# A change to a kernel

A Trainium2 kernel in raw Bass. Each change is traced through the code before it is run; then its result is given, and at the end why.

## The inputs

The reference program's inputs, by name, type and shape:

~~~text
L0_attn_resid: float32 [4, 1024, 256]
L0_attn_norm_w: float32 [256]
L0_attn_skip_w: float32 [512, 256]
L0_attn_in_w: float32 [512, 256]
L0_attn_conv_w: float32 [512, 4]
L0_attn_conv_b: float32 [512]
L0_attn_wd1: float32 [128, 512]
L0_attn_wd2: float32 [512, 128]
L0_attn_wd2_b: float32 [512]
L0_attn_wB: float32 [16, 512]
L0_attn_wC: float32 [16, 512]
L0_attn_A_log: float32 [512, 16]
L0_attn_W_D: float32 [512]
L0_attn_out_w: float32 [256, 512]
L0_ffn_Wr: float32 [256, 8]
L0_ffn_W1: float32 [8, 256, 512]
L0_ffn_V1: float32 [8, 256, 512]
L0_ffn_W2: float32 [8, 512, 256]
~~~

## The kernel

This version passes the check below. Parts that the changes do not touch are left out, as marked.

~~~python
import concourse.bass as bass
from concourse import mybir
from contextlib import ExitStack
F32 = mybir.dt.float32
I32 = mybir.dt.int32
ALU = mybir.AluOpType
ACT = mybir.ActivationFunctionType
AX = mybir.AxisListType
P = 128
BATCH, SEQ, D = 4, 1024, 256
E, N, R, TAPS = 512, 16, 128, 4
EXPERTS, FF, TOPK = 8, 512, 2
EPS = 1e-5
TOKENS = BATCH * SEQ
KD, KE = D // P, E // P
CH = 256
SUB = CH // P
CHUNKS = TOKENS // CH
CPB = SEQ // CH
TT = TOKENS // P
JT = TOKENS * TOPK // P + EXPERTS
GROUPS = ((0, SUB), (SUB, TT))
STAT_VAR, STAT_RMS, STAT_LN = (1, 19), (9, 27), (18, 36)
STAT_LOGITS, STAT_MASK, STAT_END = 39, 58, 76
# ... lines 25 to 36 stand in the diff
    1: [2, 2, 5, 10, 17],
    14: [2, 2, 4, 11, 16],
    15: [2, 2, 5, 9, 13],
    "other": [2, 2, 4, 11, 13],
}
F_PLACES = {
    0: [1, 3, 4, 6, 8, 9, 11, 13, 13, 15, 16, 17, 20, 21, 21, 23, 25, 27],
    1: [1, 4, 6, 6, 9, 12, 13, 14, 16, 17, 19, 20, 21, 23, 24, 25, 31],
    14: [1, 5, 8, 10, 10, 13, 13, 14, 16, 16, 19, 20, 21, 22, 23, 25, 26, 28],
    15: [1, 4, 8, 9, 15, 16, 18, 21, 23, 24, 25, 26, 27, 29],
    "other": [0, 1, 7, 8, 10, 11, 13, 14, 15, 16, 20, 21, 22, 22, 24, 27, 28, 31],
}
# ... lines 49 to 58 stand in the diff
def pieces(c):
    at = [[] for _ in range(2 * N)]
    def put(table, kinds, chunk):
        for place, kind in zip(table.get(c, table["other"]), kinds):
            at[place].append((kind + (chunk,)) if len(kind) > 1 else (kind[0], 0, chunk))
    if c >= 1:
        put(O_PLACES, O_PIECES, c - 1)
    if c + 1 < CHUNKS:
        put(B_PLACES, B_PIECES, c + 1)
    places = F_PLACES.get(c, F_PLACES["other"])
    if c == 0:
        work = [("R", i) for i in range(TT // 2 + 2)]
    elif c == 1:
        work = [("D", i) for i in range(TT // 2)] + [("FB", -1)]
    elif c < LAST_FFN:
        first = TPC * (c - FIRST_FFN)
        work = [(kind, first + k) for k in range(TPC) for kind in ("FA", "FB", "FC")]
    elif c == LAST_FFN:
        work = [("FA", JT), ("FC", JT)] + [("S", t) for t in range(len(places) - 2)]
    else:
        work = [("S", t) for t in range(TT - SUB - len(places), TT - SUB)]
    assert len(work) == len(places)
    for place, piece in zip(places, work):
        at[place].append(piece)
    if c == CHUNKS - 1:
        for q, place in enumerate(LAST_GATE):
            at[place].append(("O2", q, c))
    if c == 0:
        for place, kind in zip(RA_PLACES, ("RA", "RC", "RD", "RP", "RB", "RE")):
            at[place].append((kind,))
    return at
def prologue():
# ... lines 91 to 101 stand in the diff
def ahead(t):
    return [0, 1] if t == 0 else [t + 1] if t < TT - SUB else []
def banks_of(piece):
    kind = piece[0]
    if kind == "B2":
        return ["G"] if piece[1] == 0 else ["V"]
    if kind == "O3":
        return ["H"] if piece[1] == 0 else ["V"]
    if kind == "FA":
        return (["H"] if piece[1] < JT else []) + (["G"] if piece[1] > 0 else [])
    if kind == "FB":
        return (["V"] if piece[1] >= 0 else []) + (["X"] if piece[1] + 1 < JT else [])
    if kind == "FC":
# ... lines 115 to 121 stand in the diff
    begins = {}
    uses, count = {}, {"H": 0, "V": 0, "X": 0, "G": 0}
    def walk(piece):
        for b in banks_of(piece):
            uses[b, piece] = count[b]
            count[b] += 1
    for piece in order:
# ... lines 129 to 131 left out
        for place in pieces(c):
            for piece in place:
                walk(piece)
    for piece in epilogue():
        walk(piece)
    return uses, begins
def mamba_moe(nc, x, norm_w, skip_wT, in_wT, conv_w, conv_b, wd1T, wd2T, wd2_b, wBCT, A_log, W_D, out_wT,
              Wr, W1, V1, W2, ident, tri, cst, out):
    USES, BEGINS = count_uses()
    ctx = ExitStack()
    with ctx:
        def sb(name, shape, dt=F32):
            return ctx.enter_context(nc.sbuf_tensor(name, shape, dt))
        def sem(name):
            return ctx.enter_context(nc.semaphore(name))
# ... lines 147 to 152 stand in the diff
        v1 = sb("v1", [P, EXPERTS * WE])
        w2 = sb("w2", [P, EXPERTS * WE])
        inw = sb("inw", [P, KD, E])
        skw = sb("skw", [P, KD, E])
        wd1 = sb("wd1", [P, KE, R])
        wd2 = sb("wd2", [P, E])
        wbc = sb("wbc", [P, KE, 2 * N])
        outw = sb("outw", [P, KE, D])
# ... lines 161 to 167 left out
        idn = sb("idn", [P, P])
# ... lines 169 to 183 left out
        xch = sb("xch", [P, 2, SUB, D])
        rnT = sb("rnT", [P, 2, KD, CH])
        xin = sb("xin", [P, KE, TAPS - 1 + CH])
        xc = sb("xc", [P, KE, CH])
        tap = sb("tap", [P, 2, CH])
        tqB = sb("tqB", [P, 2, CH])
# ... lines 190 to 203 stand in the diff
        th = sb("th", [P, FF])
        g1 = sb("g1", [P, FF])
# ... lines 206 to 217 stand in the diff
        ld_small = sem("ld_small")
        ld_late = sem("ld_late")
        ld_x = [sem(f"ld_x{i}") for i in range(4)]
        bst = sem("bst")
# ... lines 222 to 230 left out
        full = {b: sem("full_" + b) for b in "HVXG"}
        free = {b: sem("free_" + b) for b in "HVXG"}
# ... lines 233 to 238 left out
        x2r = sem("x2r")
        dtr = sem("dtr")
        spx = sem("spx")
        dlt = sem("dlt")
        uu = sem("uu")
        tqo = sem("tqo")
# ... lines 245 to 252 stand in the diff
        s_hT = sem("s_hT")
        s_acc = sem("s_acc")
        xn_r = sem("xn_r")
# ... lines 256 to 270 left out
        def at_least(eng, s, value):
            if value > 0:
                eng.wait_ge(s, value)
        def wait_full(eng, b, piece):
            at_least(eng, full[b], USES[b, piece] + 1)
        def wait_free(eng, b, piece):
            at_least(eng, free[b], USES[b, piece])
        def wait_taken(eng, b, piece):
            at_least(eng, free[b], USES[b, piece] + 1)
        def gate_place(q, c):
            return tqB[:, :, :] if q == 1 and c == CHUNKS - 1 else tqO[:, :, :]
        def add_delta(eng, ops, c):
            eng.wait_ge(spx, 6 * c + 6)
            wait_taken(eng, "V", ("B4", 0, c))
            ops.tensor_tensor(delta[:, c % 2, :, :], delta[:, c % 2, :, :], y1[:, :, :], ALU.add).then_inc(dlt, 1)
# ... lines 286 to 292 stand in the diff
            ops.tensor_tensor(y1[:, 2 * q:2 * q + 2, :], y1[:, 2 * q:2 * q + 2, :], gate_place(q, c),
                              ALU.mult).then_inc(gate, 1)
        FIRST_LOADS, SMALL_LOADS, LATE_LOADS = 5, 7, 5
# ... lines 296 to 298 left out
        def _(sp):
            def load_quarter(t):
                sp.dma_start(xall[:, t:t + 8, :], x_rows[t * P:(t + 8) * P, :].rearrange("(t p) d -> p t d", p=P)).then_inc(ld_x[t // 8], 16)
            def load_chunk(c):
                if c >= 2:
                    wait_full(sp, "G", ("B1", 0, c - 2))
                sp.dma_start(xch[:, c % 2, :, :], x_rows[c * CH:(c + 1) * CH, :].rearrange("(s p) d -> p s d", p=P)).then_inc(ld_xch[c % 2], 16)
            def load_tile(j):
                if j >= 2:
                    wait_full(sp, "X", ("FB", j - 3))
                sp.dma_start(tok[:, j % 2, :], xbuf[j * P:(j + 1) * P, :]).then_inc(ld_xs[j % 2], 16)
            def load_sum(t):
                i = t % 2
                at_least(sp, o_out[i], 16 * (t // 2))
                sp.dma_start(sbuf_x[i], x_rows[t * P:(t + 1) * P, :]).then_inc(ld_s[i], 16)
# ... lines 314 to 323 stand in the diff
                    t = SUB * c + s
                    if c < CHUNKS - 1:
                        sp.dma_start(mbuf[t * P:(t + 1) * P, :], mst[:, s, :]).then_inc(m_out[s], 16)
                elif kind == "R" and piece[1] < 8:
                    sp.wait_ge(zero_set, 2)
                    a0, a1 = piece[1] * JT // 8, (piece[1] + 1) * JT // 8
                    sp.dma_start(xbuf.rearrange("(p a) d -> p a d", p=P)[:, a0:a1, :],
                                 gT[:, 0:D].unsqueeze(1).to_broadcast([P, a1 - a0, D])).then_inc(zeroed, 16)
                elif kind == "D" and piece[1] == TT // 2 - 1:
                    sp.wait_ge(xn_r, 2 * TT)
                    sp.dma_start(w1[:, :].rearrange("p (e k f) -> p e k f", e=EXPERTS, k=KD), W1.rearrange("e (k p) f -> p e k f", p=P)).then_inc(ld_w, 16)
                elif kind == "RE":
                    sp.wait_ge(stat, STAT_END)
                    sp.dma_start(v1[:, :].rearrange("p (e k f) -> p e k f", e=EXPERTS, k=KD), V1.rearrange("e (k p) f -> p e k f", p=P)).then_inc(ld_w, 16)
                    sp.dma_start(w2[:, :].rearrange("p (e k f) -> p e k f", e=EXPERTS, k=FF // P), W2.rearrange("e (k p) f -> p e k f", p=P)).then_inc(ld_w, 16)
                elif kind == "FB" and piece[1] == -1:
                    for i in range(RING):
                        sp.wait_ge(disp[i], 16 * 2 * TT // RING)
                    load_tile(0)
                    load_tile(1)
                elif kind == "FA" and piece[1] + 2 < JT:
                    load_tile(piece[1] + 2)
                elif kind == "FC" and piece[1] > 0:
                    j = piece[1] - 1
                    wait_taken(sp, "X", piece)
                    sp.dma_start(ybuf[j * P:(j + 1) * P, :], tok[:, 2 + j % 2, :]).then_inc(y_out[j % 2], 16)
                elif kind == "LD":
                    load_sum(TT - 1)
                elif kind == "S":
                    t = piece[1]
                    if t == 0:
                        for k in range(2):
                            sp.wait_ge(y_out[k], 16 * JT // 2)
                    for tn in ahead(t):
                        load_sum(tn)
                    sp.wait_ge(sums, 3 * (t + 1))
                    sp.dma_start(out_rows[t * P:(t + 1) * P, :], sbuf_m[t % 2]).then_inc(o_out[t % 2], 16)
# ... lines 361 to 369 left out
            ):
                for dst, src in loads:
                    sp.dma_start(dst, src).then_inc(done, 16)
            for t in range(0, TT, 8):
                load_quarter(t)
            for dst, src in [(wrt[:, :, :], Wr.rearrange("(k p) e -> p k e", p=P)),
                             (outw[:, :, :], out_wT.rearrange("(k p) d -> p k d", p=P)),
                             (skw[:, :, :], skip_wT.rearrange("(k p) e -> p k e", p=P)),
                             (trim, tri), (csts, cst)]:
                sp.dma_start(dst, src).then_inc(ld_late, 16)
# ... lines 380 to 388 stand in the diff
                sp.wait_ge(o_out[i], 16 * TT // 2)
                sp.wait_ge(m_out[i], 16 * (CHUNKS - 1))
                sp.wait_ge(y_out[i], 16 * JT // 2)
        @block.scalar
        def _(act):
            act.dma_start(idn[:, :], ident).then_inc(ld_first, 16)
# ... lines 395 to 402 left out
            act.wait_ge(ld_first, 16 * FIRST_LOADS)
            def exps(u):
                c, n = divmod(u, N)
# ... lines 406 to 420 stand in the diff
                    c = piece[2]
                    act.wait_ge(ld_xch[c % 2], 16 * (c // 2 + 1))
                    for s in range(SUB):
                        t = SUB * c + s
                        nc.scalar.activation(xch[:, c % 2, s, :], xch[:, c % 2, s, :], ACT.Identity,
                                             bias=nm2[:, t:t + 1], scale=s2[:, t:t + 1]).then_inc(z_done, 1)
                    wait_full(act, "G", piece)
                    if c >= 2:
                        wait_full(act, "G", ("O2", 1, c - 2))
                    for k in range(KD):
                        ins = nc.scalar.activation(rnT[:, c % 2, k, :], bank["G"][:, k * CH:(k + 1) * CH], ACT.Identity,
                                                   scale=nw[:, k:k + 1])
                    ins.then_inc(free["G"], 1)
                elif kind == "B2":
# ... lines 435 to 437 left out
                    if q == 0:
# ... lines 439 to 442 left out
                        else:
                            src = xin[:, :, CH:CH + TAPS - 1]
                        nc.scalar.activation(xin[:, :, 0:TAPS - 1], src, ACT.Copy).then_inc(halo, 1)
                    act.wait_ge(halo, c + 1)
                    wait_full(act, b, piece)
                    nc.scalar.activation(xin[:, 2 * q:2 * q + 2, TAPS - 1:], bank[b][:, :].rearrange("p (k t) -> p k t", k=2),
                                         ACT.Copy).then_inc(free[b], 1)
                elif kind == "X2":
# ... lines 451 to 464 stand in the diff
                                         ACT.Copy).then_inc(free["G"], 1)
                elif kind == "B4":
                    c = piece[2]
                    if c >= 1:
                        at_least(act, dlt, c)
                    if c >= 2:
                        wait_full(act, "V", ("O3", 1, c - 2))
                        act.wait_ge(uu, c - 1)
                    for q, b in enumerate("HV"):
                        wait_full(act, b, piece)
                        for i in range(2):
# ... lines 476 to 478 left out
                            ins = nc.scalar.activation(delta[:, c % 2, e, :], bank[b][:, i * CH:(i + 1) * CH], ACT.Relu,
                                                       bias=db[:, e:e + 1])
                        ins.then_inc(free[b], 1)
                elif kind == "SP":
                    c = piece[2]
                    act.wait_ge(spx, 6 * c + 4)
                    nc.scalar.activation(y1[:, :, :], y1[:, :, :], ACT.Exp, scale=-1.0).then_inc(spx, 1)
                    act.wait_ge(spx, 6 * c + 5)
# ... lines 487 to 497 stand in the diff
                    if c < CHUNKS - 1:
                        at_least(act, gate, 2 * c + q)
# ... lines 500 to 505 stand in the diff
                    s, c = piece[1], piece[2]
                    b = "HV"[s]
                    t = SUB * c + s
                    wait_full(act, b, piece)
                    at_least(act, m_out[s], 16 * c)
                    nc.scalar.activation(mst[:, s, :], bank[b][:, 0:D], ACT.Identity, bias=nmr[:, t:t + 1]).then_inc(free[b], 1)
                elif kind == "R":
                    i = piece[1]
                    if i < TT // 2:
                        if i >= 2:
                            wait_full(act, "V", ("R", i - 1))
                        for t in (2 * i, 2 * i + 1):
                            nc.scalar.activation(tok[:, t % 4, :], xall[:, t, :], ACT.Identity, bias=nmr[:, t:t + 1],
                                                 scale=rstd[:, t:t + 1]).then_inc(xn_r, 1)
                    if 1 <= i <= TT // 2:
                        for k, t in enumerate((2 * i - 2, 2 * i - 1)):
                            wait_full(act, "HV"[k], piece)
                            at_least(act, lgt, t - 1)
                            nc.scalar.activation(xT[:, k, :, :], bank["HV"[k]][:, 0:D].rearrange("p (k t) -> p k t", k=KD),
                                                 ACT.Copy).then_inc(free["HV"[k]], 1)
# ... lines 526 to 528 left out
                elif kind == "D":
                    for t in (2 * piece[1], 2 * piece[1] + 1):
# ... lines 531 to 534 left out
                        nc.scalar.activation(ring[t % RING], xall[:, t, :], ACT.Identity, bias=nmr[:, t:t + 1],
                                             scale=rstd[:, t:t + 1]).then_inc(xn_r, 1)
# ... lines 537 to 546 left out
                elif kind == "FB":
                    j = piece[1]
                    if j + 1 < JT:
# ... lines 550 to 552 left out
                        nc.scalar.activation(xT[:, (j + 1) % 2, :, :], bank["X"][:, 0:D].rearrange("p (k t) -> p k t", k=KD),
                                             ACT.Copy).then_inc(free["X"], 1)
                    if j >= 0:
                        wait_full(act, "V", piece)
                        nc.scalar.activation(vs[:, :], bank["V"][:, :], ACT.Copy).then_inc(free["V"], 1)
                elif kind == "FC" and piece[1] > 0:
# ... lines 559 to 564 left out
                    nc.scalar.activation(tok[:, 2 + j % 2, :], bank["X"][:, 0:D], ACT.Copy).then_inc(free["X"], 1)
            for piece in prologue():
                if piece == ("X2", 0, 0):
                    act.wait_ge(ld_small, 16 * SMALL_LOADS)
                    nc.scalar.activation(Am[:, :, :], Am[:, :, :], ACT.Exp).then_inc(aprep, 1)
                if piece == ("ST",):
                    roots(1)
                do(piece)
            act.wait_ge(wprep, 5)
            exps(0)
# ... lines 575 to 583 stand in the diff
        @block.gpsimd
        def _(pool):
            nc.gpsimd.memset(gT[:, :], 0.0).then_inc(zero_set, 1)
            nc.gpsimd.memset(edge[:, :, :], 0.0).then_inc(zero_set, 1)
            pool.wait_ge(ld_small, 16 * SMALL_LOADS)
            for w, k in ((wd1[:, :, :], 0.5), (wbc[:, :, 0:N], 0.25), (wbc[:, :, N:2 * N], 0.5), (WD[:, :], 0.5)):
                nc.gpsimd.tensor_scalar(w, w, k, 1.0, ALU.mult, ALU.mult).then_inc(wprep, 1)
            pool.wait_ge(aprep, 1)
# ... lines 592 to 603 stand in the diff
                    nc.gpsimd.indirect_dma_start(
                        out=gbuf[t % 2][:, k * D:(k + 1) * D], out_offset=None, in_=ybuf,
                        in_offset=bass.IndirectOffsetOnAxis(ap=sl[:, t:t + 1], axis=0)).then_inc(gat[t % 2], 16)
            def do(piece):
                kind = piece[0]
                if kind == "R" and piece[1] == 2:
                    pool.wait_ge(ld_late, 16 * LATE_LOADS)
                    nc.gpsimd.tensor_scalar(outw[:, :, :], outw[:, :, :], 0.5, 1.0, ALU.mult, ALU.mult).then_inc(wprep, 1)
                elif kind == "CV" and piece[2] not in DVE_CONV:
                    e, c = piece[1], piece[2]
# ... lines 614 to 620 stand in the diff
                                                       ALU.mult, ALU.mult if w else ALU.add)
                    product(xc[:, e, :], 0, cb[:, e:e + 1]).then_inc(cvs, 1)
                    product(tap[:, 0, :], 1, 1.0).then_inc(cvs, 1)
                    product(tap[:, 1, :], 2, 1.0).then_inc(cvs, 1)
                    pool.wait_ge(cvs, first + 3)
                    nc.gpsimd.tensor_tensor(xc[:, e, :], xc[:, e, :], tap[:, 0, :], ALU.add).then_inc(cvs, 1)
                    pool.wait_ge(cvs, first + 4)
                    product(tap[:, 0, :], 3, 1.0).then_inc(cvs, 1)
                    nc.gpsimd.tensor_tensor(xc[:, e, :], xc[:, e, :], tap[:, 1, :], ALU.add).then_inc(cvs, 1)
                    pool.wait_ge(cvs, first + 6)
                    nc.gpsimd.tensor_tensor(xc[:, e, :], xc[:, e, :], tap[:, 0, :], ALU.add).then_inc(conv, 1)
                    pool.wait_ge(conv, KE * c + e + 1)
# ... lines 633 to 668 left out
            for c in range(CHUNKS):
                at = pieces(c)
                for n in range(N):
# ... lines 672 to 674 left out
                    for piece in at[2 * n]:
                        do(piece)
                    pool.wait_ge(s_scan, 4 * u + 4)
                    nc.gpsimd.tensor_copy(carry[:, n, :], hb[:, u % 2, :, CH - 1]).then_inc(s_cc, 1)
                    for piece in at[2 * n + 1]:
                        do(piece)
            for piece in epilogue():
                do(piece)
# ... lines 683 to 699 stand in the diff
                    at_least(pe, s_acc, 2 * (u - 1) + s + 1)
                    for e in range(KE):
                        mm = pe.transpose(hps[s][:, e * P:(e + 1) * P], hb[:, u % 2, e, s * P:(s + 1) * P], idn[:, :])
                    mm.then_inc(s_hT, 1)
            def do(piece):
                kind = piece[0]
                if kind == "B1":
                    c = piece[2]
                    wait_free(pe, "G", piece)
                    for s in range(SUB):
                        pe.wait_ge(z_done, SUB * c + s + 1)
                        for k in range(KD):
                            mm = pe.transpose(bank["G"][:, k * CH + s * P:k * CH + (s + 1) * P],
                                              xch[:, c % 2, s, k * P:(k + 1) * P], idn[:, :])
                    mm.then_inc(full["G"], 1)
                elif kind == "B2" or kind == "O2":
# ... lines 716 to 719 left out
                    wait_taken(pe, "G", ("B1", 0, c))
                    for i in range(2):
                        e = 2 * q + i
                        for k in range(KD):
                            mm = pe.matmul(bank[b][:, i * CH:(i + 1) * CH], w[:, k, e * P:(e + 1) * P],
                                           rnT[:, c % 2, k, :], start=(k == 0), stop=(k == KD - 1))
                    mm.then_inc(full[b], 1)
                elif kind == "B3":
                    c = piece[2]
                    wait_free(pe, "G", piece)
                    pe.wait_ge(x2r, 2 * c + 2)
# ... lines 731 to 734 left out
                    for s in range(SUB):
                        for k in range(KE):
                            mm = pe.matmul(bank["G"][:, CH + s * 2 * N:CH + (s + 1) * 2 * N], x2[:, c % 2, k, s * P:(s + 1) * P],
                                           wbc[:, k, :], start=(k == 0), stop=(k == KE - 1))
                    mm.then_inc(full["G"], 1)
                elif kind == "B4":
                    c = piece[2]
                    wait_taken(pe, "G", ("B3", 0, c))
                    for q, b in enumerate("HV"):
                        wait_free(pe, b, piece)
                        for i in range(2):
                            e = 2 * q + i
                            mm = pe.matmul(bank[b][:, i * CH:(i + 1) * CH], wd2[:, e * P:(e + 1) * P], dtT[:, :],
                                           start=True, stop=True)
# ... lines 749 to 760 stand in the diff
                    for q, b in enumerate("HV"):
                        wait_free(pe, b, piece)
                        for s in range(SUB):
                            for i in range(2):
                                e = 2 * q + i
                                mm = pe.transpose(bank[b][:, i * CH + s * P:i * CH + (s + 1) * P],
                                                  yac[:, c % 2, s, e * P:(e + 1) * P], idn[:, :])
                        mm.then_inc(full[b], 1)
                elif kind == "O3":
# ... lines 770 to 775 left out
                    for k in range(KE):
                        mm = pe.matmul(bank[b][:, 0:D], y1[:, k, s * P:(s + 1) * P], outw[:, k, :],
                                       start=(k == 0), stop=(k == KE - 1))
                    mm.then_inc(full[b], 1)
                elif kind == "R":
# ... lines 781 to 783 left out
                    if i >= 2:
                        for k, t in enumerate((2 * i - 4, 2 * i - 3)):
                            wait_taken(pe, "HV"[k], ("R", i - 1))
                            for kd in range(KD):
                                mm = pe.matmul(bank["X"][:, t * EXPERTS:(t + 1) * EXPERTS], xT[:, k, kd, :], wrt[:, kd, :],
                                               start=(kd == 0), stop=(kd == KD - 1))
                            mm.then_inc(lgt, 1)
                    if 1 <= i <= TT // 2:
                        for k, t in enumerate((2 * i - 2, 2 * i - 1)):
                            wait_free(pe, "HV"[k], piece)
                            pe.wait_ge(xn_r, t + 1)
                            for kd in range(KD):
                                mm = pe.transpose(bank["HV"[k]][:, kd * P:(kd + 1) * P], tok[:, t % 4, kd * P:(kd + 1) * P], idn[:, :])
# ... lines 797 to 803 left out
                elif kind == "FA":
                    j = piece[1]
                    if j < JT:
# ... lines 807 to 812 left out
                        for k in range(KD):
                            mm = pe.matmul(bank["H"][:, :], xT[:, j % 2, k, :], w1[:, bass.ds(col + k * FF, FF)],
                                           start=(k == 0), stop=(k == KD - 1))
                        mm.then_inc(full["H"], 1)
                    if j > 0:
                        wait_free(pe, "G", piece)
                        pe.wait_ge(s_g, j)
                        for k in range(FF // P):
                            mm = pe.transpose(bank["G"][:, k * P:(k + 1) * P], vs[:, k * P:(k + 1) * P], idn[:, :])
                        mm.then_inc(full["G"], 1)
                elif kind == "FB":
                    j = piece[1]
                    if j + 1 < JT:
# ... lines 826 to 829 left out
                        for k in range(KD):
                            mm = pe.transpose(bank["X"][:, k * P:(k + 1) * P], tok[:, (j + 1) % 2, k * P:(k + 1) * P], idn[:, :])
                        mm.then_inc(full["X"], 1)
                    if j >= 0:
                        wait_free(pe, "V", piece)
                        for k in range(KD):
                            mm = pe.matmul(bank["V"][:, :], xT[:, j % 2, k, :], v1[:, bass.ds(columns[j] + k * FF, FF)],
                                           start=(k == 0), stop=(k == KD - 1))
                        mm.then_inc(full["V"], 1)
                elif kind == "FC" and piece[1] > 0:
                    j = piece[1] - 1
                    wait_taken(pe, "G", ("FA", j + 1))
                    wait_free(pe, "X", piece)
                    for k in range(FF // P):
                        mm = pe.matmul(bank["X"][:, 0:D], gT[:, k * P:(k + 1) * P], w2[:, bass.ds(columns[j] + k * D, D)],
                                       start=(k == 0), stop=(k == FF // P - 1))
                    mm.then_inc(full["X"], 1)
            columns = {}
            for piece in prologue():
                do(piece)
            for c in range(CHUNKS):
# ... lines 851 to 857 stand in the diff
                        turn_states(u - 1)
                    for piece in at[2 * n + 1]:
                        do(piece)
            turn_states(N * CHUNKS - 1)
            for piece in epilogue():
                do(piece)
        @block.vector
        def _(dve):
# ... lines 866 to 872 left out
            def statistics(g):
# ... lines 874 to 896 left out
                link(v.tensor_tensor(r, r, var, ALU.mult))
# ... lines 898 to 901 left out
                link(v.tensor_tensor(s, s, rs, ALU.mult))
                link(v.scalar_tensor_tensor(out=nmr[:, t0:t1], in0=mean, scalar=-1.0, in1=rs, op0=ALU.mult, op1=ALU.mult))
                link(v.scalar_tensor_tensor(out=nm2[:, t0:t1], in0=mean, scalar=-1.0, in1=s, op0=ALU.mult, op1=ALU.mult))
# ... lines 905 to 920 stand in the diff
                if n == 0 and c >= 2:
                    wait_full(dve, "V", ("O1", 0, c - 2))
                for s in range(SUB):
                    dve.wait_ge(s_hT, 2 * u + s + 1)
                    at_least(dve, s_acc, 2 * (u - 1) + s + 1)
                    scale = BC[:, c % 2, s, N + n:N + n + 1]
# ... lines 927 to 968 left out
            def router_counts():
# ... lines 970 to 972 left out
                v.tensor_copy(tot, bank["V"][:, 0:TT * EXPERTS].rearrange("p (t e) -> p t e", t=TT)).then_inc(free["V"], 1)
# ... lines 974 to 985 left out
                v.tensor_tensor(slot, inc, bank["H"][:, 0:TT * EXPERTS].rearrange("p (t e) -> p t e", t=TT), ALU.add).then_inc(free["H"], 1)
                wait_taken(dve, "H", ("RP",))
            def router_slots():
# ... lines 989 to 1001 left out
                link(v.tensor_scalar(fl, fl, float(EXPERTS - 1), float(WE), ALU.min, ALU.mult))
                link(v.tensor_copy(te[:, :], fl))
                assert done[0] == STAT_END, done
            def do(piece):
                kind = piece[0]
                if kind == "CV" and piece[2] in DVE_CONV:
# ... lines 1008 to 1015 stand in the diff
                    for w in range(1, TAPS):
                        dve.wait_ge(cvd, first + w)
                        v.scalar_tensor_tensor(out=xc[:, e, :], in0=xin[:, e, w:w + CH], scalar=cw[:, e, w:w + 1],
                                               in1=xc[:, e, :], op0=ALU.mult, op1=ALU.add).then_inc(cvd if w < TAPS - 1 else conv, 1)
                elif kind == "X2":
                    q, c = piece[1], piece[2]
                    dve.wait_ge(tqb, 2 * c + q + 1)
                    if q == 0 and c >= 2:
                        dve.wait_ge(uu, c - 1)
                    v.scalar_tensor_tensor(out=x2[:, c % 2, 2 * q:2 * q + 2, :], in0=tqB[:, :, :], scalar=1.0,
                                           in1=xc[:, 2 * q:2 * q + 2, :], op0=ALU.add, op1=ALU.mult).then_inc(x2r, 1)
                elif kind == "O1":
# ... lines 1028 to 1030 left out
                    if c >= 1:
                        wait_full(dve, "V", ("O3", 1, c - 1))
                    dve.wait_ge(dlt, min(c + 2, CHUNKS))
# ... lines 1034 to 1074 left out
                    v.scalar_tensor_tensor(out=g1[:, :], in0=th[:, :], scalar=1.0, in1=bank["H"][:, :],
                                           op0=ALU.add, op1=ALU.mult).then_inc(free["H"], 1)
                elif kind == "S":
# ... lines 1078 to 1082 left out
                    else:
                        dve.wait_ge(ld_s[i], 32 * (t // 2) + 16)
                        mamba = mst[:, i, :]
                        wait_taken(dve, "HV"[i], ("O3", i, CHUNKS - 1))
                        dve.wait_ge(o_out[i], 16 * (t // 2))
                    v.scalar_tensor_tensor(out=sbuf_m[i], in0=sbuf_x[i], scalar=r1[:, t:t + 1], in1=mamba,
                                           op0=ALU.mult, op1=ALU.add).then_inc(sums, 1)
                    dve.wait_ge(gat[i], 32 * (t // 2 + 1))
                    for k, wt in enumerate((wt1, wt2)):
                        dve.wait_ge(sums, 3 * t + k + 1)
                        v.scalar_tensor_tensor(out=sbuf_m[i], in0=gbuf[i][:, k * D:(k + 1) * D], scalar=wt[:, t:t + 1],
                                               in1=sbuf_m[i], op0=ALU.mult, op1=ALU.add).then_inc(sums, 1)
            dve.wait_ge(ld_first, 16 * FIRST_LOADS)
            for piece in prologue():
                do(piece)
            for c in range(CHUNKS):
                at = pieces(c)
# ... lines 1100 to 1105 stand in the diff
                        sum_states(u - 1)
                    for piece in at[2 * n + 1]:
                        do(piece)
            sum_states(N * CHUNKS - 1)
            for piece in epilogue():
                do(piece)
# ... lines 1112 to 1137 left out
~~~

## The check

Each version is built for the chip and then run in the instruction-level simulator with its race detector on. The run must end, and the outputs must be finite and agree with the reference within bounds. A version can fail by a data race, a semaphore race, a deadlock, NaN or inf, wrong values, a read of memory that it has not written, or a refusal by the build. The simulator fills memory that was never written with NaN and refuses most reads of bytes that still belong to an earlier tile. The race detector takes semaphore waits and drains, with what follows from them, as order. Queue order serves between TensorE's matmuls and transposes, except in the row-tile case below; on another engine it does not order a compute instruction's write after an earlier compute instruction's read, whatever the distance. It also counts as data races, when nothing orders them, two engines on one PSUM bank and 32-partition quadrant, reads included; two matmuls from different row tiles of one tiling mode into one bank and quadrant; and two Pool instructions in which different Q7 cores both read or both write the same 16 partitions, the cores being counted from each operand's start partition. A wait on an engine's compute instruction covers its earlier compute instructions. Most reads of SBUF or PSUM bytes last written under another tensor's name are refused, padding included.

## Change 1, to the kernel above

~~~diff
--- before.py
+++ after.py
@@ -25,12 +25,12 @@
 SLOTS = JT * P
 WE = KD * FF
 assert WE == (FF // P) * D
-B_PIECES = [("B1",), ("B2", 0), ("CV", 0), ("B2", 1), ("CV", 1), ("X2", 0), ("CV", 2), ("CV", 3), ("X2", 1), ("B3",), ("B4",), ("SP",), ("DL",), ("U",), ("B5",)]
+B_PIECES = [("B1",), ("B2", 0), ("CV", 0), ("B2", 1), ("CV", 1), ("X2", 0), ("CV", 2), ("CV", 3), ("X2", 1), ("B3",), ("B5",), ("B4",), ("SP",), ("DL",), ("U",)]
 B_PLACES = {
-    0: [3, 5, 7, 8, 9, 10, 12, 14, 17, 18, 22, 23, 24, 24, 28],
-    1: [5, 7, 7, 10, 10, 11, 12, 14, 15, 18, 20, 20, 20, 22, 27],
-    14: [5, 7, 7, 9, 9, 10, 12, 14, 15, 17, 18, 20, 22, 23, 27],
-    "other": [5, 7, 8, 9, 9, 10, 12, 14, 15, 18, 21, 23, 24, 26, 29],
+    0: [3, 5, 7, 8, 9, 10, 12, 14, 17, 18, 20, 22, 23, 24, 24],
+    1: [5, 7, 7, 10, 10, 11, 12, 14, 15, 18, 19, 20, 20, 20, 22],
+    14: [5, 7, 7, 9, 9, 10, 12, 14, 15, 17, 18, 18, 20, 22, 23],
+    "other": [5, 7, 8, 9, 9, 10, 12, 14, 15, 18, 20, 21, 23, 24, 26],
 }
 O_PIECES = [("O1",), ("O2", 0), ("O2", 1), ("O3", 0), ("O3", 1)]
 O_PLACES = {
@@ -49,10 +49,11 @@
 RA_PLACES = [29, 29, 29, 30, 30, 30]
 LAST_GATE = (25, 27)
 DVE_CONV = (0, 1, 2, 14, 15)
-ACT_PRODUCTS = {1: 2, 14: 2}
+DVE_PRODUCTS = {1: (1, 3, 5, 7, 9, 11, 13)}
 DVE_DELTA = (2,)
 DVE_GATE = (0,)
 RING = 8
+BROWS = 8
 FIRST_FFN, LAST_FFN = 2, 14
 TPC = JT // (LAST_FFN - FIRST_FFN)
 assert TPC * 3 == len(F_PLACES["other"])
@@ -91,11 +92,18 @@
     b2 = [("B2", q, 0) for q in range(KE // 2)]
     convs = [("CV", e, 0) for e in range(KE)]
     x2 = [("X2", q, 0) for q in range(KE // 2)]
-    return [("B1", 0, 0)] + b2 + convs + x2 + [(k, 0, 0) for k in ("B3", "B4", "SP", "DL", "U")] + [("ST",), ("B5", 0, 0)]
+    return [("B1", 0, 0)] + b2 + convs + x2 + [(k, 0, 0) for k in ("B3", "B5", "B4", "SP", "DL", "U")] + [("ST",)]
+def on_vector(u):
+    return u % N in DVE_PRODUCTS.get(u // N, ())
+def vector_products(u):
+    return sum(on_vector(w) for w in range(u + 1))
 def gpsimd_products(u):
-    return 2 * (u + 1) - scalar_products(u)
-def scalar_products(u):
-    return sum(share * min(max(u + 1 - N * c, 0), N) for c, share in ACT_PRODUCTS.items())
+    return u + 1 - vector_products(u)
+def row_loads(c, n):
+    if n + BROWS - 1 < N:
+        return [N * c + n + BROWS - 1]
+    first = {13: (0, 1), 14: (2, 3), 15: (4, 5, 6)}.get(n, ())
+    return [N * (c + 1) + k for k in first] if c + 1 < CHUNKS else []
 def epilogue():
     last = CHUNKS - 1
     return [("LD",), ("O1", 0, last), ("O3", 0, last), ("O3", 1, last)] + [("S", t) for t in range(TT - SUB, TT)]
@@ -115,7 +123,7 @@
         return ["X"] if piece[1] > 0 else []
     if kind == "R":
         return ["H", "V"] if 1 <= piece[1] <= TT // 2 else []
-    return {"B1": ["G"], "B3": ["G"], "B4": ["H", "V"], "B5": ["H", "V"], "O1": ["H", "V"], "O2": ["G"],
+    return {"B1": ["G"], "B3": ["G"], "B4": ["H", "V"], "B5": ["G"], "O1": ["H", "V"], "O2": ["G"],
             "RP": ["H", "V"]}.get(kind, [])
 def count_uses():
     order = list(prologue())
@@ -147,6 +155,7 @@
         xbuf = nc.dram_tensor("xbuf", (SLOTS, D), F32, kind="Internal").ap()
         ybuf = nc.dram_tensor("ybuf", (SLOTS, D), F32, kind="Internal").ap()
         mbuf = nc.dram_tensor("mbuf", (TOKENS, D), F32, kind="Internal").ap()
+        brow_d = nc.dram_tensor("brows", (CHUNKS * N, CH), F32, kind="Internal").ap()
         x_rows = x.rearrange("b l d -> (b l) d")
         out_rows = out.rearrange("b l d -> (b l) d")
         w1 = sb("w1", [P, EXPERTS * WE])
@@ -190,14 +199,14 @@
         tqO = sb("tqO", [P, 2, CH])
         x2 = sb("x2", [P, 2, KE, CH])
         delta = sb("delta", [P, 2, KE, CH])
-        uT = sb("uT", [P, 2, SUB, E])
+        ue = sb("ue", [P, 2, KE, CH])
         yac = sb("yac", [P, 2, SUB, E])
         y1 = sb("y1", [P, KE, CH])
         BC = sb("BC", [P, 2, SUB, 2 * N])
         dtT = sb("dtT", [P, CH])
         carry = sb("carry", [P, N, KE])
-        aexp = sb("aexp", [P, 2, KE, CH])
-        ub = sb("ub", [P, 2, SUB, E])
+        bbc = sb("bbc", [P, BROWS, CH])
+        ub = sb("ub", [P, 2, KE, CH])
         hb = sb("hb", [P, 2, KE, CH])
         tok = sb("tok", [P, 4, D])
         xT = sb("xT", [P, 2, KD, P])
@@ -206,12 +215,13 @@
         vs = sb("vs", [P, FF])
         gT = sb("gT", [P, FF])
         mst = sb("mst", [P, 2, D])
+        brow = tqB[0:N, 0, :]
         xall = w1[:, :].rearrange("p (t d) -> p t d", t=TT)
         rt = v1[:, :].rearrange("p (k t e) -> p k t e", k=WE * EXPERTS // (TT * EXPERTS), t=TT)
         trim = w2[:, 0:P]
         ones = w2[:, P:2 * P]
         csts = w2[:, 2 * P:2 * P + cst.shape[1]]
-        bps = [ctx.enter_context(nc.psum_tensor(f"bps{i}", [P, 512], F32)) for i in range(2)]
+        aps = [ctx.enter_context(nc.psum_tensor(f"aps{i}", [P, 512], F32)) for i in range(2)]
         hps = [ctx.enter_context(nc.psum_tensor(f"hps{i}", [P, 512], F32)) for i in range(2)]
         bank = {b: ctx.enter_context(nc.psum_tensor(f"bank{b}", [P, 512], F32)) for b in "HVXG"}
         ld_first = sem("ld_first")
@@ -245,8 +255,9 @@
         gate = sem("gate")
         m_out = [sem("m_out0"), sem("m_out1")]
         s_ub = sem("s_ub")
-        s_uba = sem("s_uba")
-        s_bT = sem("s_bT")
+        s_ubd = sem("s_ubd")
+        brow_w = sem("brow_w")
+        ld_bb = [sem(f"ld_bb{i}") for i in range(BROWS)]
         s_a = sem("s_a")
         s_scan = sem("s_scan")
         s_cc = sem("s_cc")
@@ -286,7 +297,10 @@
         def scale_by_delta(eng, ops, c):
             eng.wait_ge(dlt, c + 1)
             eng.wait_ge(x2r, 2 * c + 2)
-            ops.tensor_tensor(xc[:, :, :], delta[:, c % 2, :, :], x2[:, c % 2, :, :], ALU.mult).then_inc(uu, 1)
+            ops.tensor_tensor(ue[:, c % 2, :, :], delta[:, c % 2, :, :], x2[:, c % 2, :, :], ALU.mult).then_inc(uu, 1)
+        def wait_product(eng, u):
+            at_least(eng, s_ub, gpsimd_products(u))
+            at_least(eng, s_ubd, vector_products(u))
         def apply_gate(eng, ops, q, c):
             wait_taken(eng, "G", ("O2", q, c))
             wait_taken(eng, "HV"[q], ("O1", 0, c))
@@ -314,10 +328,23 @@
                 if t < TT - SUB:
                     sp.wait_ge(m_out[i], 16 * (t // 2 + 1))
                     sp.dma_start(sbuf_m[i], mbuf[t * P:(t + 1) * P, :]).then_inc(ld_s[i], 16)
+            def load_row(u):
+                if u >= BROWS:
+                    wait_product(sp, u - BROWS)
+                if u % N == 0:
+                    sp.wait_ge(brow_w, 16 * (u // N + 1))
+                sp.dma_start(bbc[:, u % BROWS, :], brow_d[u:u + 1, :].to_broadcast([P, CH])).then_inc(ld_bb[u % BROWS], 16)
             def do(piece):
                 kind = piece[0]
                 if kind == "B1" and piece[2] + 1 < CHUNKS:
                     load_chunk(piece[2] + 1)
+                elif kind == "B5":
+                    c = piece[2]
+                    wait_taken(sp, "G", piece)
+                    sp.dma_start(brow_d[N * c:N * (c + 1), :], brow).then_inc(brow_w, 16)
+                    if c == 0:
+                        for u in range(BROWS - 1):
+                            load_row(u)
                 elif kind == "O3":
                     s, c = piece[1], piece[2]
                     wait_taken(sp, "HV"[s], piece)
@@ -380,9 +407,12 @@
             for piece in prologue():
                 do(piece)
             for c in range(CHUNKS):
-                for place in pieces(c):
-                    for piece in place:
+                at = pieces(c)
+                for n in range(N):
+                    for piece in at[2 * n] + at[2 * n + 1]:
                         do(piece)
+                    for u in row_loads(c, n):
+                        load_row(u)
             for piece in epilogue():
                 do(piece)
             for i in range(2):
@@ -406,15 +436,10 @@
                 if n == 0:
                     act.wait_ge(dlt, c + 1)
                 for e in range(KE):
-                    at_least(act, s_scan, 4 * (u - 2) + e + 1)
-                    nc.scalar.activation(aexp[:, u % 2, e, :], delta[:, c % 2, e, :], ACT.Exp,
+                    if e % 2 == 0:
+                        at_least(act, s_scan, 4 * (u - 1) + e + 2)
+                    nc.scalar.activation(aps[e // 2][:, (e % 2) * CH:(e % 2 + 1) * CH], delta[:, c % 2, e, :], ACT.Exp,
                                          scale=Am[:, e, n:n + 1]).then_inc(s_a, 1)
-                if ACT_PRODUCTS.get(c, 0):
-                    wait_taken(act, "V", ("B5", 0, c))
-                    act.wait_ge(s_bT, 2 * (u - 1))
-                    for s in range(SUB - ACT_PRODUCTS[c], SUB):
-                        nc.scalar.activation(ub[:, u % 2, s, :], uT[:, c % 2, s, :], ACT.Identity,
-                                             scale=BC[:, c % 2, s, n:n + 1]).then_inc(s_uba, 1)
             def do(piece):
                 kind = piece[0]
                 if kind == "B1":
@@ -451,14 +476,14 @@
                     q, c = piece[1], piece[2]
                     act.wait_ge(conv, KE * c + 2 * q + 2)
                     at_least(act, x2r, 2 * c + q)
+                    at_least(act, brow_w, 16 * c)
                     nc.scalar.activation(tqB[:, :, :], xc[:, 2 * q:2 * q + 2, :], ACT.Tanh, scale=0.5).then_inc(tqb, 1)
                 elif kind == "B3":
                     c = piece[2]
                     wait_full(act, "G", piece)
-                    at_least(act, s_ub, gpsimd_products(N * (c - 1) - 1))
-                    at_least(act, s_uba, scalar_products(N * (c - 1) - 1))
                     at_least(act, s_acc, 2 * N * (c - 1))
                     if c >= 1:
+                        wait_full(act, "G", ("B5", 0, c - 1))
                         wait_full(act, "V", ("B4", 0, c - 1))
                     nc.scalar.activation(dtT[:, :], bank["G"][:, 0:CH], ACT.Copy)
                     nc.scalar.activation(BC[:, c % 2, :, :], bank["G"][:, CH:CH + SUB * 2 * N].rearrange("p (s n) -> p s n", s=SUB),
@@ -487,11 +512,9 @@
                     nc.scalar.activation(y1[:, :, :], y1[:, :, :], ACT.Ln, bias=1.0).then_inc(spx, 1)
                 elif kind == "B5":
                     c = piece[2]
-                    at_least(act, s_ub, gpsimd_products(N * (c - 1) - 1))
-                    at_least(act, s_uba, scalar_products(N * (c - 1) - 1))
-                    for s, b in enumerate("HV"):
-                        wait_full(act, b, piece)
-                        nc.scalar.activation(uT[:, c % 2, s, :], bank[b][:, :], ACT.Copy).then_inc(free[b], 1)
+                    wait_full(act, "G", piece)
+                    act.wait_ge(x2r, 2 * c + 2)
+                    nc.scalar.activation(brow, bank["G"][0:N, 0:CH], ACT.Copy).then_inc(free["G"], 1)
                 elif kind == "O2":
                     q, c = piece[1], piece[2]
                     wait_full(act, "G", piece)
@@ -500,6 +523,7 @@
                     else:
                         act.wait_ge(gate, 2 * c)
                         act.wait_ge(x2r, 2 * CHUNKS)
+                        act.wait_ge(brow_w, 16 * CHUNKS)
                     nc.scalar.activation(gate_place(q, c), bank["G"][:, :].rearrange("p (k t) -> p k t", k=2), ACT.Tanh,
                                          scale=0.5).then_inc(tqo, 1)
                 elif kind == "O3":
@@ -575,9 +599,11 @@
             for c in range(CHUNKS):
                 at = pieces(c)
                 for n in range(N):
+                    for piece in at[2 * n]:
+                        do(piece)
                     if N * c + n + 1 < N * CHUNKS:
                         exps(N * c + n + 1)
-                    for piece in at[2 * n] + at[2 * n + 1]:
+                    for piece in at[2 * n + 1]:
                         do(piece)
             for piece in epilogue():
                 do(piece)
@@ -592,12 +618,14 @@
             nc.gpsimd.tensor_scalar(Am[:, :, :], Am[:, :, :], -1.0, 1.0, ALU.mult, ALU.mult).then_inc(wprep, 1)
             def products(u):
                 c, n = divmod(u, N)
+                if on_vector(u):
+                    return
                 if n == 0:
-                    wait_taken(pool, "V", ("B5", 0, c))
-                at_least(pool, s_bT, 2 * (u - 1))
-                for s in range(SUB - ACT_PRODUCTS.get(c, 0)):
-                    nc.gpsimd.tensor_scalar(ub[:, u % 2, s, :], uT[:, c % 2, s, :], BC[:, c % 2, s, n:n + 1], 1.0,
-                                            ALU.mult, ALU.mult).then_inc(s_ub, 1)
+                    pool.wait_ge(uu, c + 1)
+                pool.wait_ge(ld_bb[u % BROWS], 16 * (u // BROWS + 1))
+                at_least(pool, s_scan, 4 * (u - 1))
+                nc.gpsimd.tensor_tensor(ub[:, u % 2, :, :], ue[:, c % 2, :, :],
+                                        bbc[:, u % BROWS, :].unsqueeze(1).to_broadcast([P, KE, CH]), ALU.mult).then_inc(s_ub, 1)
             def gather(t):
                 at_least(pool, sums, 3 * (t - 1))
                 for k, sl in enumerate((sl1, sl2)):
@@ -614,7 +642,7 @@
                     b = "G" if e < 2 else "V"
                     wait_taken(pool, b, ("B2", e // 2, c))
                     if c >= 1:
-                        wait_full(pool, "V", ("B5", 0, c - 1))
+                        pool.wait_ge(x2r, 2 * c)
                     first = 6 * (KE * (c - len([k for k in DVE_CONV if k < c])) + e)
                     def product(dst, w, add):
                         return nc.gpsimd.tensor_scalar(dst, xin[:, e, w:w + CH], cw[:, e, w:w + 1], add,
@@ -683,17 +711,6 @@
         @block.tensor
         def _(pe):
             pe.wait_ge(ld_first, 16 * FIRST_LOADS)
-            def turn_products(u):
-                pe.wait_ge(s_ub, gpsimd_products(u))
-                at_least(pe, s_uba, scalar_products(u))
-                for q in range(2):
-                    at_least(pe, s_scan, 4 * (u - 1) + 2 * q + 2)
-                    for s in range(SUB):
-                        for i in range(2):
-                            e = 2 * q + i
-                            mm = pe.transpose(bps[q][:, i * CH + s * P:i * CH + (s + 1) * P],
-                                              ub[:, u % 2, s, e * P:(e + 1) * P], idn[:, :])
-                    mm.then_inc(s_bT, 1)
             def turn_states(u):
                 pe.wait_ge(s_scan, 4 * u + 4)
                 for s in range(SUB):
@@ -749,12 +766,11 @@
                         mm.then_inc(full[b], 1)
                 elif kind == "B5":
                     c = piece[2]
-                    pe.wait_ge(uu, c + 1)
-                    for s, b in enumerate("HV"):
-                        wait_free(pe, b, piece)
-                        for e in range(KE):
-                            mm = pe.transpose(bank[b][:, e * P:(e + 1) * P], xc[:, e, s * P:(s + 1) * P], idn[:, :])
-                        mm.then_inc(full[b], 1)
+                    wait_free(pe, "G", piece)
+                    wait_taken(pe, "G", ("B3", 0, c))
+                    for s in range(SUB):
+                        mm = pe.transpose(bank["G"][0:N, s * P:(s + 1) * P], BC[:, c % 2, s, 0:N], idn[:, :])
+                    mm.then_inc(full["G"], 1)
                 elif kind == "O1":
                     c = piece[2]
                     pe.wait_ge(s_acc, 2 * N * (c + 1))
@@ -851,7 +867,6 @@
                 at = pieces(c)
                 for n in range(N):
                     u = N * c + n
-                    turn_products(u)
                     for piece in at[2 * n]:
                         do(piece)
                     if u >= 1:
@@ -905,16 +920,24 @@
                 link(v.tensor_scalar(r, rs, 1.0, None, ALU.add))
                 assert done[0] == STAT_LN[g]
             statistics(0)
+            def products(u):
+                c, n = divmod(u, N)
+                if n == 0:
+                    dve.wait_ge(uu, c + 1)
+                dve.wait_ge(ld_bb[u % BROWS], 16 * (u // BROWS + 1))
+                at_least(dve, s_scan, 4 * (u - 1))
+                v.tensor_tensor(ub[:, u % 2, :, :], ue[:, c % 2, :, :],
+                                bbc[:, u % BROWS, :].unsqueeze(1).to_broadcast([P, KE, CH]), ALU.mult).then_inc(s_ubd, 1)
             def scans(u):
                 c, n = divmod(u, N)
                 at_least(dve, s_hT, 2 * (u - 1))
                 at_least(dve, s_cc, u - 1)
                 for e in range(KE):
                     dve.wait_ge(s_a, 4 * u + e + 1)
-                    if e % 2 == 0:
-                        dve.wait_ge(s_bT, 2 * u + e // 2 + 1)
+                    if e == 0:
+                        wait_product(dve, u)
                     first = 0.0 if c % CPB == 0 else carry[:, n, e:e + 1]
-                    v.tensor_tensor_scan(hb[:, u % 2, e, :], aexp[:, u % 2, e, :], bps[e // 2][:, (e % 2) * CH:(e % 2 + 1) * CH],
+                    v.tensor_tensor_scan(hb[:, u % 2, e, :], aps[e // 2][:, (e % 2) * CH:(e % 2 + 1) * CH], ub[:, u % 2, e, :],
                                          first, ALU.mult, ALU.add).then_inc(s_scan, 1)
             def sum_states(u):
                 c, n = divmod(u, N)
@@ -1008,8 +1031,6 @@
                     e, c = piece[1], piece[2]
                     b = "G" if e < 2 else "V"
                     wait_taken(dve, b, ("B2", e // 2, c))
-                    if c >= 1:
-                        wait_full(dve, "V", ("B5", 0, c - 1))
                     first = 3 * (KE * len([k for k in DVE_CONV if k < c]) + e)
                     v.tensor_scalar(xc[:, e, :], xin[:, e, 0:CH], cw[:, e, 0:1], cb[:, e:e + 1],
                                     ALU.mult, ALU.add).then_inc(cvd, 1)
@@ -1100,6 +1121,8 @@
                 for n in range(N):
                     u = N * c + n
                     scans(u)
+                    if on_vector(u + 1):
+                        products(u + 1)
                     for piece in at[2 * n]:
                         do(piece)
                     if u >= 1:
~~~

### Trace

1. The hunks in order.
   - B_PIECES and B_PLACES: B5 moves between B3 and B4.
   - DVE_PRODUCTS {1: seven odd n} replaces ACT_PRODUCTS; BROWS = 8.
   - prologue(): B5 moves likewise. New on_vector, vector_products and row_loads; gpsimd_products becomes u+1 minus the vector ones.
   - banks_of: B5 uses G in place of H and V.
   - DRAM brows (256 rows of 256) is added.
   - SBUF: uT becomes ue, aexp becomes bbc, ub is reshaped. brow is a view of tqB[0:16, 0, :].
   - PSUM: bps becomes aps.
   - Semaphores: s_uba and s_bT go; s_ubd, brow_w and ld_bb[0..7] come.
   - scale_by_delta writes ue; wait_product is new.
   - SP: load_row, B5 and row_loads.
   - ACT: exps writes aps, its product share goes, and waits change in X2, B3, B5 and O2. The main loop runs at[2n] before exps(u+1).
   - Pool: products is one tensor_tensor, and the CV wait changes.
   - PE: turn_products goes; B5 transposes BC.
   - DVE: products is added, scans takes aps and ub, and a CV wait goes.

2. Space. bbc is 8·256·4 = 8192 bytes per partition, and aexp was 2·4·256·4 = 8192. ue and ub are 8192 each, as uT and ub were. brow adds nothing. PSUM stays at two aps, two hps and four banks, eight in all. There is no growth.

3. Operand legality. The scan takes aps from PSUM and ub from SBUF, so only one tensor input is in PSUM, which VectorE allows. ACT writes aps in F32, a 4-byte dtype. Pool's product reads ue and bbc and writes ub, all SBUF. The B5 transpose has input [128,16] and output bank G [0:16, 128 columns], in F32. Nothing here breaks a stated rule.

4. Are the rows right? brow[n, t] holds the B half of BC, transposed. `brow_d[N * c:N * (c + 1), :]` stores rows 16c to 16c+15. Row u, broadcast over partitions, multiplies ue[e, t] = delta·x2, so the product matches the old one. The values hold.

5. Is every row loaded once, without a wait that cannot be met? In the prologue SP loads rows 0 to 6. At n = 0 row_loads gives 16c+7, and at n = 8 it gives 16c+15. At n = 13 it gives rows 0 and 1 of the next chunk, at n = 14 rows 2 and 3, at n = 15 rows 4 to 6. That is 9 + 7 = 16. Row 16(c+1) needs brow_w ≥ 16(c+2); its B5 sits at place 18 to 20, so n = 9 or 10, before n = 13. Row 16c+n+7 needs product 16c+n−1, which is earlier. For u = 16, wait_product(8) needs s_ub ≥ 9 and s_ubd ≥ 0. No cycle shows in these lines.

6. Can tqB be overwritten under brow? ACT's B5 waits x2r ≥ 2c+2, so both X2 reads are done. SP reads brow after wait_taken G. The next X2 on ACT waits brow_w ≥ 16c, which is the full count for chunks 0 to c−1. The final gate waits 16·CHUNKS. The reuse is ordered.

7. BC reuse: ACT's B3 waits for B5 of c−1 and s_acc 2N(c−1), which cover the reads of chunk c−2. PE's B5 waits `wait_taken(pe, "G", ("B3", 0, c))`, and that increment rides on the copy into BC. Read and write are both covered.

8. xc loses its reader B5. Pool's CV now waits x2r ≥ 2c. DVE's CV has only the wait on B2 being taken, but ACT issues that B2 copy after its own B5 of c−1, which waited x2r ≥ 2c, and a wait on a compute instruction covers that engine's earlier compute instructions and the waits they had passed. So the DVE rewrite follows its X2 reads.

9. ub reuse: product u waits s_scan ≥ 4(u−1), so scans of u−2 are finished and slot u%2 is free. On DVE, products(u+1) waits s_scan ≥ 4u, already reached by scans(u−1). The scan reads ub only after `wait_product(dve, u)`. ub is closed in both directions.

10. aps, writer against the previous reader. For e = 0 ACT waits s_scan ≥ 4(u−1)+2, so scans 0 and 1 of u−1 have left bank aps[0]. For e = 2 it waits 4(u−1)+4, so aps[1] is free. The backward direction is guarded per bank.

11. aps, reader against the writer of the same u. Is the bank finished being written when DVE starts to read it? The writes go to `aps[e // 2][:, (e % 2) * CH:(e % 2 + 1) * CH]`, so e = 0 and e = 1 share aps[0], 1024 bytes each of one 2 KiB bank, across all 128 partitions. DVE waits `dve.wait_ge(s_a, 4 * u + e + 1)`. At u = 0, e = 0 it needs s_a ≥ 1, met by the first exponential alone. DVE may then read aps[0] columns 0 to 255 while ACT writes columns 256 to 511 of the same bank in all four quadrants.
    ACT's e = 1 has no wait of its own, since `if e % 2 == 0` skips it, and the e = 0 wait concerns only u−1. Neither direction orders exponential 1 of u with scan 0 of u.

12. Could another wait order them? At e = 0 wait_product(0) asks s_ub ≥ 1. Pool's product 0 waits uu and ld_bb[0], neither of which ACT signals after exps(0). In the main loop DVE calls scans(0) first, with no printed wait on a later ACT instruction. ACT's e = 1 waits on nothing from DVE. The same holds for e = 2 and e = 3 in aps[1]: scan 2 needs s_a ≥ 4u+3, and exponential 3 comes after it.
    In a middle trip, u = 40, scan 0 needs s_a ≥ 161 and the partner is the 162nd. Some trips may be ordered by a DVE piece that waits for an ACT piece issued after exps(u), but not u = 0. In the old code the exponentials went to SBUF, and the PSUM operand bps was waited for a whole bank at a time.

13. Does the memory allow it? The Trainium skill's PSUM page says that two different engines on one bank and 32-partition quadrant collide even at disjoint columns, with wrong reads or dropped writes, and that guarding must be per bank and quadrant. The check counts such a pair as a data race. The suspicion stands.

14. Remaining places. G is in use by B1, B2, B3, B5 and O2; PE waits wait_free, and count_uses walks B5 in the same place order. ue of chunk c overwrites chunk c−2, whose products were waited for by DVE's scans long before; where U is issued is left out.

15. Weighing. The layout, row counts and buffer reuse hold. The defect is the forward guard of aps: it counts single exponentials while two of them share a bank. It arises at u = 0, on the first pair, and does not depend on data. A deadlock or build refusal has no printed support. The forecast is a data race reported as a PSUM bank conflict between ACT's write and DVE's scan in aps[0].

Verdict before the run: it fails with a data race (chance of passing: 5 in 100).

### Result

The version failed with a data race.

~~~text
PsumBankConflict: PSUM bank conflict (core 0): DVE READ(aps0) and the earlier Activation WRITE(aps0) both use PSUM bank 0, partitions 0-31, and nothing orders them: the earlier instruction is Activation instruction #31 and engine DVE is only synchronized with Activation instructions through #30.
Prior Instruction I-1514 : ACT Activation out=[dt.float32@aps0_set+256:[[512, 128], [1, 256]]] in=[dt.float32@delta_set+256:[[2048, 128], [1, 256]], 0, dt.float32@Am_set+16:[[64, 128], [1, 1]], 0] func=ActivationFunctionType.Exp  update:S[s_a]++1
Current Instruction I-16804 : DVE TensorScalarPtr wait:S[s_ub]>=1 out=[dt.float32@hb_set:[[2048, 128], [1, 256]]] in=[dt.float32@aps0_set:[[512, 128], [1, 256]], 0, dt.float32@ub_set:[[2048, 128], [1, 256]]] op0=AluOpType.mult reverse0=False op1=AluOpType.add reverse1=False apply_transpose=False is_tensor_scalar_addr=False is_scalar_tensor_tensor=True is_tensor_tensor_scan=True negate_second_output=False  update:S[s_scan]++1
~~~

## Trying a fix

Step 11 found it: `dve.wait_ge(s_a, 4 * u + e + 1)` counts one exponential, while `aps0` holds two. ACT's I-1514 writes `aps0_set+256`, the e = 1 half, as Activation #31; DVE's I-16804, scan 0, is synchronized only through #30. The even scan must await both writes; `aps[1]` has the same slip.

~~~diff
--- before.py
+++ after.py
@@ -934,5 +934,6 @@
                 at_least(dve, s_cc, u - 1)
                 for e in range(KE):
-                    dve.wait_ge(s_a, 4 * u + e + 1)
+                    if e % 2 == 0:
+                        dve.wait_ge(s_a, 4 * u + e + 2)
                     if e == 0:
                         wait_product(dve, u)
~~~

Scans 0 and 1 now follow `s_a` at 4u+2, scans 2 and 3 follow 4u+4, so both halves of each `aps` bank are written before it is read. The odd exponential waits for nothing beyond its even partner, so no cycle arises, and ACT's backward guard already counts whole banks. No space is added. The remaining risk is a second fault hidden by this early stop, in the moved B5, the row loads or left-out lines. Chance of passing: 82 in 100.

The patched version passed the check.

The run confirms that awaiting both writes of a bank clears the reported pair and that no second fault shows in the simulator; the patched version was not run on a chip. The patch cures the fault. It gives up only the overlap of an even scan with the odd exponential of its own bank, which the bank rule forbids, and keeps the whole change. The `aps[1]` half was mended by the same line, though no message reported it. No further place shows in the printed code.

## Why change 1 failed

The Trainium skill's PSUM page decides the case: two engines must be kept apart per bank and 32-partition quadrant, so disjoint columns give no protection. Before the change the exponentials went to `aexp` in SBUF, where a wait per slice was enough, and the PSUM operand `bps` was awaited a bank at a time through `s_bT`.

A chip is exposed too: the page measured ScalarE and VectorE in one bank and quadrant raising `PSUM_COLLISION`; colliding reads mostly got wrong data, while a write that collided only with a read, as here, landed intact.

The trace in hindsight. The forecast was right. Steps 11 to 13 decided it, and they hold; step 14's list of the users of G leaves out FA, which `banks_of` also gives G. The recounts hold: 9 + 7 = 16 rows per chunk, and 161 against the 162nd exponential at u = 40. The patched version changes only the `s_a` wait, so its pass supports the closures of steps 5 to 10 in the simulator. The slots of U are printed in `B_PLACES`, but the lines that issue it, which step 14 left open, are left out; the pass raises no fault there.

To carry over. When one engine writes slices into PSUM and another engine reads them, check that each write and each read in the same bank and 32-partition quadrant are ordered, one way or the other, even where they touch different slices. A wait for the consumer's own slice alone, enough in SBUF, leaves the other writes to that bank open unless something else orders them.
